# A change to a kernel

A Trainium2 kernel in raw Bass for eight cores. Each change is traced through the code before it is run; then its result is given, and at the end why.

## The inputs

From the reference program:

~~~python
kernel_name = 'mk_dlrm_tower_d1_rec_r8_9563c3'
~~~

The reference program's inputs, by name, type and shape, before any split over the cores:

~~~text
dense_ctx: float32 [2048, 16]
ids: int32 [2048, 39]
tbl_0: float32 [125000, 16]
tbl_1: float32 [125000, 16]
tbl_2: float32 [1250, 16]
tbl_3: float32 [12500, 16]
tbl_4: float32 [12500, 16]
tbl_5: float32 [12500, 16]
tbl_6: float32 [1000, 16]
tbl_7: float32 [125000, 16]
tbl_8: float32 [12500, 16]
tbl_9: float32 [125000, 16]
tbl_10: float32 [1250, 16]
tbl_11: float32 [1250, 16]
tbl_12: float32 [125000, 16]
tbl_13: float32 [1250, 16]
tbl_14: float32 [12500, 16]
tbl_15: float32 [125000, 16]
tbl_16: float32 [1000, 16]
tbl_17: float32 [125000, 16]
tbl_18: float32 [1250, 16]
tbl_19: float32 [125000, 16]
tbl_20: float32 [125000, 16]
tbl_21: float32 [1000, 16]
tbl_22: float32 [1250, 16]
tbl_23: float32 [12500, 16]
tbl_24: float32 [12500, 16]
tbl_25: float32 [1250, 16]
tbl_26: float32 [12500, 16]
tbl_27: float32 [1250, 16]
tbl_28: float32 [1250, 16]
tbl_29: float32 [1000, 16]
tbl_30: float32 [1250, 16]
tbl_31: float32 [125000, 16]
tbl_32: float32 [1250, 16]
tbl_33: float32 [12500, 16]
tbl_34: float32 [1250, 16]
tbl_35: float32 [1000, 16]
tbl_36: float32 [1250, 16]
tbl_37: float32 [1250, 16]
tbl_38: float32 [125000, 16]
W_top1: float32 [272, 512]
b_top1: float32 [512]
W_top2: float32 [512, 256]
b_top2: float32 [256]
W_top3: float32 [256, 1]
L0_rec_w0: float32 [39, 39, 128]
L0_rec_w1: float32 [39, 64, 128]
L0_rec_w2: float32 [39, 64, 128]
L0_rec_b0: float32 [128]
L0_rec_b1: float32 [128]
L0_rec_b2: float32 [128]
~~~

## The kernel

This version passes the check below.

~~~python
from collections import namedtuple
from contextlib import ExitStack
import concourse.bass as bass
from concourse import mybir
F32 = mybir.dt.float32
F32R = mybir.dt.float32r
I32 = mybir.dt.int32
ALU = mybir.AluOpType
ACT = mybir.ActivationFunctionType
AX_X = mybir.AxisListType.X
CORES = 8
P = 128
FIELDS = 39
D = 16
S = 128
HALF = S // 2
ROWS = 256
CHUNKS = 16
CHUNK_ROWS = [ROWS // CHUNKS] * CHUNKS
ROW0 = [sum(CHUNK_ROWS[:c]) for c in range(CHUNKS)]
RW = CHUNK_ROWS[0]
W = RW * D
JT = 3
T0 = 7
ROWS0 = JT * FIELDS
LAST0 = (JT - 1) * FIELDS
PARTS0 = [range(0, 4), range(4, T0)]
XROWS = 64
TK = 20
GT = 5
PARTS = TK // GT
SPLIT = [3, 2, 3, 2]
MAX_SPLIT = max(SPLIT)
SPLITS = sum(SPLIT)
WHOLES = TK - SPLITS
SPLIT_TILES = [(layer, part * GT + at) for layer in (1, 2) for part in range(PARTS) for at in range(SPLIT[part])]
WHOLE_TILES = [(layer, part * GT + at) for layer in (1, 2) for part in range(PARTS) for at in range(SPLIT[part], GT)]
PRODS = 5
HIGHS = 5
LOWS = 5
AHEAD = 3
SLOTS = AHEAD * PARTS
LAG = 2
STEP = P // RW
LOOKUPS = -(-FIELDS // STEP)
N_LOOKUPS = CHUNKS * LOOKUPS
LOOKUP0 = [c * LOOKUPS for c in range(CHUNKS)]
AGAIN = -(-(JT * T0 - 1) // STEP)
GATHER_FIRST = 4
WARM = 16
Group = namedtuple("Group", "layer chunk part")
def lookups(c):
    return [(f0, min(STEP, FIELDS - f0)) for f0 in range(0, FIELDS, STEP)]
def sequence():
    order = [Group(0, 0, part) for part in range(len(PARTS0))]
    for c in range(CHUNKS):
        order += [Group(1, c, part) for part in range(PARTS)]
        if c + 1 < CHUNKS:
            order += [Group(0, c + 1, part) for part in range(len(PARTS0))]
        if c:
            order += [Group(2, c - 1, part) for part in range(PARTS)]
    return order + [Group(2, CHUNKS - 1, part) for part in range(PARTS)]
GROUPS = sequence()
INDEX = {g: n for n, g in enumerate(GROUPS)}
def first_of(layer, c):
    return INDEX[Group(layer, c, 0)]
def last_of(layer, c):
    return INDEX[Group(layer, c, (len(PARTS0) if layer == 0 else PARTS) - 1)]
SUBS = [n for n, g in enumerate(GROUPS) if g.layer]
SUB_OF = {n: s for s, n in enumerate(SUBS)}
def subs_until(n):
    return sum(m <= n for m in SUBS)
def tiles_in(g):
    return len(PARTS0[g.part]) if g.layer == 0 else GT
def split_at(layer, part):
    return (layer - 1) * SPLITS + sum(SPLIT[:part])
def whole_at(layer, part):
    return (layer - 1) * WHOLES + sum(GT - many for many in SPLIT[:part])
def build(nc, dense_t_in, ids, table, w0_fwd, w0_swp, w12, small, wt1, wt2, out):
    H1 = wt1.shape[1]
    H2 = wt2.shape[1]
    M1, M2 = H1 // P, H2 // P
    ctx = ExitStack()
    with ctx:
        def sb(name, shape, dt=F32):
            return ctx.enter_context(nc.sbuf_tensor(name, shape, dt))
        def bank(name):
            return ctx.enter_context(nc.psum_tensor(name, [P, 512], F32))
        def sem(name):
            return ctx.enter_context(nc.semaphore(name))
        x0_rows = nc.dram_tensor("x0_rows", (CHUNKS * XROWS * W,), F32, kind="Internal")
        w0_sb = sb("w0_sb", [P, T0, S])
        w_whole = sb("w_whole", [P, 2 * WHOLES, S])
        w_high = sb("w_high", [P, 2 * SPLITS, S], F32R)
        w_low = sb("w_low", [P, 2 * SPLITS, S], F32R)
        ids_sb = sb("ids_sb", [P, 2, N_LOOKUPS], I32)
        rows_sb = sb("rows_sb", [P, N_LOOKUPS], I32)
        emb = sb("emb", [P, N_LOOKUPS, D])
        pair0 = sb("pair0", [P, 2, T0, W])
        x0_three = sb("x0_three", [P, 2, W])
        xh = sb("xh", [P, SLOTS, GT, W])
        prod = sb("prod", [P, PRODS, GT, W])
        high = sb("high", [P, HIGHS, MAX_SPLIT, W], F32R)
        low = sb("low", [P, LOWS, MAX_SPLIT, W], F32R)
        direct01 = sb("direct01", [P, 2, W])
        direct2 = sb("direct2", [P, 2, W])
        sum01 = sb("sum01", [P, ROWS])
        sum2 = sb("sum2", [P, ROWS])
        small_sb = sb("small_sb", [P, small.shape[1]])
        dense_t = sb("dense_t", [D, ROWS])
        wt1_sb = sb("wt1_sb", [P, 2, H1])
        wt1d_sb = sb("wt1d_sb", [D, H1])
        wt2_sb = sb("wt2_sb", [P, M1, H2])
        h1 = sb("h1", [P, M1, ROWS])
        h2 = sb("h2", [P, M2, ROWS])
        y_sb = sb("y_sb", [1, ROWS])
        bias_sb = small_sb[:, 0:3]
        bt1_sb = small_sb[:, 3:3 + M1]
        bt2_sb = small_sb[:, 3 + M1:3 + M1 + M2]
        wt3_sb = small_sb[:, 3 + M1 + M2:3 + M1 + 2 * M2].unsqueeze(2)
        PIECES = 2
        stage = [xh[:, 2 * PARTS + i].rearrange("p t w -> p (t w)")[:, 0:SPLITS * S]
                 .rearrange("p (t s) -> p t s", s=S) for i in range(PIECES)]
        w0_swapped = prod[:, PRODS - 1].rearrange("p t w -> p (t w)")[:, 0:T0 * S].rearrange("p (t s) -> p t s", s=S)
        z0, z1, z2 = bank("z0"), bank("z1"), [bank("z2_even"), bank("z2_odd")]
        x0_ps = bank("x0_ps")
        xk1 = bank("xk1")
        xk2 = [bank("xk2_even"), bank("xk2_odd")]
        h1_ps = [b[:, 0:ROWS] for b in (z0, z1, xk1, x0_ps)]
        h2_ps = [b[:, 0:ROWS] for b in xk2]
        y_ps = z0[0:1, ROWS:2 * ROWS]
        s_ids = [sem(f"ids_loaded{i}") for i in range(2)]
        s_rows = sem("table_rows_ready")
        s_w0 = sem("w0_loaded")
        s_stage = [sem(f"w_stage_loaded{i}") for i in range(PIECES)]
        s_whole = sem("w_whole_loaded")
        s_small = sem("small_loaded")
        s_w0zero = sem("w0_zeroed")
        s_w0sum = sem("w0_summed")
        s_whigh = sem("w_high_ready")
        s_wlow = sem("w_low_ready")
        s_wzero = sem("w_whole_zeroed")
        s_gather = [sem(f"looked_up{c}") for c in range(CHUNKS)]
        s_x0 = [sem(f"x0_stored{i}") for i in range(2)]
        s_three = [sem(f"x0_three_loaded{i}") for i in range(2)]
        s_pair0 = [sem(f"pair0_loaded{i}") for i in range(2)]
        s_xh = [sem(f"xh_loaded{slot}") for slot in range(SLOTS)]
        s_x0ps = sem("x0_ps_ready")
        s_xk1 = sem("xk1_ready")
        s_xk2 = sem("xk2_ready")
        s_prod = sem("products_made")
        s_high = sem("highs_made")
        s_low = sem("lows_made")
        s_main = sem("groups_summed")
        s_lowsum = sem("lows_summed")
        s_z = [sem(f"z{layer}_read") for layer in range(3)]
        s_red01 = sem("direct01_reduced")
        s_red2 = sem("direct2_reduced")
        s_top = sem("top_weights_loaded")
        s_h1 = sem("h1_products")
        s_h1a = sem("h1_ready")
        s_h2 = sem("h2_products")
        s_h2a = sem("h2_ready")
        s_y = sem("y_products")
        s_ya = sem("y_ready")
        s_out = sem("out_stored")
        block = ctx.enter_context(nc.Block())
        def x0_at(c, field):
            return (c * XROWS + field) * W
        def xh_slot(c, part):
            return (c * PARTS + part) % SLOTS
        def xh_loads(c):
            return 2 * 16 * (c // AHEAD + 1)
        def z_of(layer, c):
            return (z0, z1, z2[c % 2])[layer][:, 0:W]
        def prod_tiles(n):
            g = GROUPS[n]
            return prod[0:ROWS0 if g.layer == 0 else P, n % PRODS, 0:tiles_in(g), :]
        def prod_sub(s):
            many = SPLIT[GROUPS[SUBS[s]].part]
            return prod[:, SUBS[s] % PRODS, 0:many, :]
        def high_sub(s):
            return high[:, s % HIGHS, 0:SPLIT[GROUPS[SUBS[s]].part], :]
        def low_sub(s):
            return low[:, s % LOWS, 0:SPLIT[GROUPS[SUBS[s]].part], :]
        def piece(i):
            return slice(i * SPLITS, (i + 1) * SPLITS)
        @block.sync
        def _(sp):
            for i, some in enumerate((slice(0, LOOKUPS), slice(LOOKUPS, N_LOOKUPS))):
                sp.dma_start(ids_sb[:, :, some], ids[:, :, some]).then_inc(s_ids[i], 16)
            def store_x0(c):
                sp.wait_ge(s_gather[c], 16 * LOOKUPS)
                full, used = LOOKUPS - 1, RW * lookups(c)[-1][1]
                for field, n0, n1, rows in ((0, 0, full, P), (0, full, LOOKUPS, used), (FIELDS, 0, AGAIN, P)):
                    sp.dma_start(bass.AP(x0_rows, x0_at(c, field) + n0 * P * D, [[D, rows], [P * D, n1 - n0], [1, D]]),
                                 emb[0:rows, LOOKUP0[c] + n0:LOOKUP0[c] + n1, :]).then_inc(s_x0[c % 2], 16)
            def wait_stored(c):
                sp.wait_ge(s_x0[c % 2], 16 * 3 * (c // 2 + 1))
            def load_pair0(c):
                wait_stored(c)
                if c >= 2:
                    sp.wait_ge(s_prod, last_of(0, c - 2) + 1)
                    sp.wait_ge(s_x0ps, c - 1)
                for j in range(JT):
                    sp.dma_start(x0_three[j * FIELDS:(j + 1) * FIELDS, c % 2, :],
                                 bass.AP(x0_rows, x0_at(c, 0), [[W, FIELDS], [1, W]])).then_inc(s_three[c % 2], 16)
                for j in range(JT):
                    sp.dma_start(pair0[j * FIELDS:(j + 1) * FIELDS, c % 2],
                                 bass.AP(x0_rows, x0_at(c, j * T0), [[W, FIELDS], [1, T0 * W]])
                                 ).then_inc(s_pair0[c % 2], 16)
            def load_xh(c, part):
                slot = xh_slot(c, part)
                for lo, field in ((0, 2 * part), (HALF, 2 * part + 1)):
                    sp.dma_start(xh[lo:lo + HALF, slot],
                                 bass.AP(x0_rows, x0_at(c, field * GT), [[0, HALF], [1, GT * W]])
                                 ).then_inc(s_xh[slot], 16)
            store_x0(0)
            for c in range(AHEAD):
                load_pair0(c)
                store_x0(c + 1)
                if c == AHEAD - 1:
                    sp.wait_ge(s_wlow, PIECES)
                for part in range(PARTS):
                    load_xh(c, part)
            sp.dma_start(wt1_sb[:], wt1[0:2 * P, :].rearrange("(k p) m -> p k m", p=P)).then_inc(s_top, 16)
            sp.dma_start(wt1d_sb[:], wt1[2 * P:2 * P + D, :]).then_inc(s_top, 16)
            sp.dma_start(wt2_sb[:], wt2.rearrange("(k p) m -> p k m", p=P)).then_inc(s_top, 16)
            for c in range(3, CHUNKS):
                load_pair0(c)
                if c + 1 < CHUNKS:
                    store_x0(c + 1)
                for part in range(PARTS):
                    sp.wait_ge(s_prod, INDEX[Group(2, c - AHEAD, part)] + 1)
                    load_xh(c, part)
            sp.wait_ge(s_ya, 1)
            sp.dma_start(out.rearrange("b o -> o b"), y_sb[:]).then_inc(s_out, 16)
            sp.wait_ge(s_out, 16)
        @block.gpsimd
        def _(pool):
            def look_up(at):
                pool.indirect_dma_start(emb[:, at, :], None, table,
                                        bass.IndirectOffsetOnAxis(ap=rows_sb[:, at:at + 1], axis=0)
                                        ).then_inc(s_gather[at // LOOKUPS], 16)
            for i, some in enumerate((slice(0, LOOKUPS), slice(LOOKUPS, N_LOOKUPS))):
                pool.wait_ge(s_ids[i], 16)
                pool.tensor_tensor(rows_sb[:, some], ids_sb[:, 0, some], ids_sb[:, 1, some], ALU.add).then_inc(s_rows, 1)
                pool.wait_ge(s_rows, i + 1)
                for n in range(some.start, min(some.stop, GATHER_FIRST * LOOKUPS)):
                    look_up(n)
            at = GATHER_FIRST * LOOKUPS
            for s in range(len(SUBS)):
                pool.wait_ge(s_high, s + 1)
                if s >= LOWS:
                    pool.wait_ge(s_lowsum, s - LOWS + 1)
                pool.tensor_tensor(low_sub(s), prod_sub(s), high_sub(s).bitcast(F32), ALU.subtract).then_inc(s_low, 1)
                if at < N_LOOKUPS and s % (2 * PARTS) < LOOKUPS:
                    look_up(at)
                    at += 1
        @block.scalar
        def _(act):
            act.dma_start(w0_sb[0:ROWS0], w0_fwd).then_inc(s_w0, 16)
            act.dma_start(w0_swapped[0:ROWS0], w0_swp).then_inc(s_w0, 16)
            act.wait_ge(s_x0[0], 16 * 3)
            for i in range(PIECES):
                act.dma_start(stage[i], w12[:, piece(i), :]).then_inc(s_stage[i], 16)
            act.dma_start(small_sb[:], small).then_inc(s_small, 16)
            act.dma_start(dense_t[:], dense_t_in).then_inc(s_small, 16)
            act.dma_start(w_whole[:], w12[:, 2 * SPLITS:2 * TK, :]).then_inc(s_whole, 16)
            for i in range(PIECES):
                act.wait_ge(s_stage[i], 16)
                act.activation(w_high[:, piece(i), :], stage[i], ACT.Copy).then_inc(s_whigh, 1)
            act.wait_ge(s_small, 2 * 16)
            def relu(dst, layer, c, lo, hi):
                return act.activation(dst, z_of(layer, c)[lo:hi], ACT.Relu, bias=bias_sb[lo:hi, layer:layer + 1])
            def copy_x0(c):
                act.wait_ge(s_three[c % 2], 16 * JT * (c // 2 + 1))
                if c:
                    act.wait_ge(s_prod, last_of(0, c - 1) + 1)
                act.activation(x0_ps[0:ROWS0, 0:W], x0_three[0:ROWS0, c % 2, :], ACT.Copy).then_inc(s_x0ps, 1)
            def activate0(c):
                act.wait_ge(s_main, last_of(0, c) + 1)
                if c:
                    act.wait_ge(s_prod, last_of(1, c - 1) + 1)
                relu(xk1[0:HALF, 0:W], 0, c, 0, HALF)
                relu(xk1[HALF:S, 0:W], 0, c, 0, HALF).then_inc(s_xk1, 1)
                if c >= 2:
                    act.wait_ge(s_red01, c - 1)
                relu(direct01[0:HALF, c % 2, :], 0, c, HALF, S).then_inc(s_z[0], 1)
            def activate1(c):
                act.wait_ge(s_lowsum, subs_until(last_of(1, c)))
                if c >= 2:
                    act.wait_ge(s_prod, last_of(2, c - 2) + 1)
                relu(xk2[c % 2][0:HALF, 0:W], 1, c, 0, HALF)
                relu(xk2[c % 2][HALF:S, 0:W], 1, c, 0, HALF).then_inc(s_xk2, 1)
                relu(direct01[HALF:S, c % 2, :], 1, c, HALF, S).then_inc(s_z[1], 1)
            def activate2(c):
                act.wait_ge(s_lowsum, subs_until(last_of(2, c)))
                if c >= 2:
                    act.wait_ge(s_red2, c - 1)
                relu(direct2[:, c % 2, :], 2, c, 0, S).then_inc(s_z[2], 1)
            copy_x0(0)
            for n, g in enumerate(GROUPS):
                if g.layer:
                    s = SUB_OF[n]
                    act.wait_ge(s_prod, n + 1)
                    if s >= HIGHS:
                        act.wait_ge(s_main, SUBS[s - HIGHS] + 1)
                        act.wait_ge(s_low, s - HIGHS + 1)
                    act.activation(high_sub(s), prod_sub(s), ACT.Copy).then_inc(s_high, 1)
                for c in range(CHUNKS):
                    if c and n == first_of(0, c) - 3:
                        copy_x0(c)
                    if n == min(last_of(0, c) + LAG, first_of(1, c) - 1):
                        activate0(c)
                    if n == min(last_of(1, c) + LAG + 2, first_of(2, c) - 1):
                        activate1(c)
                    if n == min(last_of(2, c) + LAG + 2, len(GROUPS) - 1):
                        activate2(c)
            for m in range(M1):
                act.wait_ge(s_h1, m + 1)
                act.activation(h1[:, m, :], h1_ps[m], ACT.Relu, bias=bt1_sb[:, m:m + 1]).then_inc(s_h1a, 1)
            for m in range(M2):
                act.wait_ge(s_h2, m + 1)
                act.activation(h2[:, m, :], h2_ps[m], ACT.Relu, bias=bt2_sb[:, m:m + 1]).then_inc(s_h2a, 1)
            act.wait_ge(s_y, 1)
            act.activation(y_sb[:], y_ps, ACT.Copy).then_inc(s_ya, 1)
        @block.vector
        def _(dve):
            dve.wait_ge(s_w0, 32)
            dve.memset(w0_swapped[0:FIELDS, 0, :], 0.0).then_inc(s_w0zero, 1)
            dve.wait_ge(s_w0zero, 1)
            dve.tensor_tensor(w0_sb[0:ROWS0], w0_sb[0:ROWS0], w0_swapped[0:ROWS0], ALU.add).then_inc(s_w0sum, 1)
            for i in range(PIECES):
                dve.wait_ge(s_whigh, i + 1)
                dve.tensor_tensor(w_low[:, piece(i), :], stage[i], w_high[:, piece(i), :].bitcast(F32),
                                  ALU.subtract).then_inc(s_wlow, 1)
            dve.wait_ge(s_whole, 16)
            for layer in (1, 2):
                dve.memset(w_whole[HALF:P, layer * WHOLES - 1, :], 0.0).then_inc(s_wzero, 1)
            dve.wait_ge(s_w0sum, 1)
            def multiply(n):
                g = GROUPS[n]
                many = tiles_in(g)
                if g.layer == 0:
                    dve.wait_ge(s_pair0[g.chunk % 2], 16 * JT * (g.chunk // 2 + 1))
                    dve.wait_ge(s_x0ps, g.chunk + 1)
                    tiles = PARTS0[g.part]
                    rows, one = ROWS0, pair0[0:ROWS0, g.chunk % 2, tiles[0]:tiles[0] + many, :]
                    other = x0_ps[0:ROWS0, 0:W]
                else:
                    slot = xh_slot(g.chunk, g.part)
                    rows, one = P, xh[:, slot]
                    dve.wait_ge(s_xh[slot], xh_loads(g.chunk))
                    dve.wait_ge((None, s_xk1, s_xk2)[g.layer], g.chunk + 1)
                    other = (None, xk1, xk2[g.chunk % 2])[g.layer][:, 0:W]
                if n >= PRODS:
                    dve.wait_ge(s_main, n - PRODS + 1)
                    if subs_until(n - PRODS):
                        dve.wait_ge(s_low, subs_until(n - PRODS))
                dve.tensor_tensor(prod_tiles(n), one, other.unsqueeze(1).broadcast_to([rows, many, W]),
                                  ALU.mult).then_inc(s_prod, 1)
            def reduce01(c):
                dve.wait_ge(s_z[0], c + 1)
                dve.wait_ge(s_z[1], c + 1)
                dve.tensor_reduce(sum01[:, ROW0[c]:ROW0[c] + RW],
                                  direct01[:, c % 2, :].rearrange("s (b d) -> s b d", d=D), AX_X, ALU.add
                                  ).then_inc(s_red01, 1)
            def reduce2(c):
                dve.wait_ge(s_z[2], c + 1)
                dve.tensor_reduce(sum2[:, ROW0[c]:ROW0[c] + RW],
                                  direct2[:, c % 2, :].rearrange("s (b d) -> s b d", d=D), AX_X, ALU.add
                                  ).then_inc(s_red2, 1)
            for n in range(len(GROUPS)):
                multiply(n)
                for c in range(CHUNKS):
                    if n == min(last_of(1, c) + LAG + 5, len(GROUPS) - 1):
                        reduce01(c)
                    if n == min(last_of(2, c) + LAG + 5, len(GROUPS) - 1):
                        reduce2(c)
        @block.tensor
        def _(pe):
            def sum_main(n):
                g = GROUPS[n]
                acc = z_of(g.layer, g.chunk)
                first = g.part == 0
                free = g.chunk - 1 if g.layer == 2 else g.chunk
                if first and free > 0:
                    pe.wait_ge(s_z[g.layer], free)
                pe.wait_ge(s_prod, n + 1)
                if g.layer == 0:
                    for at, t in enumerate(PARTS0[g.part]):
                        rows = LAST0 if t == T0 - 1 else ROWS0
                        mm = pe.matmul(acc, w0_sb[0:rows, t, :], prod_tiles(n)[0:rows, at, :],
                                       start=first, stop=t == T0 - 1)
                        first = False
                    mm.then_inc(s_main, 1)
                    return
                many = GT - SPLIT[g.part]
                if g.layer == 1 and g.chunk == 0 and first:
                    pe.wait_ge(s_wzero, 2)
                    pe.wait_ge(s_wlow, PIECES)
                for at in range(many):
                    pe.matmul(acc, w_whole[:, whole_at(g.layer, g.part) + at, :],
                              prod_tiles(n)[:, SPLIT[g.part] + at, :], start=first, stop=False)
                    first = False
                s = SUB_OF[n]
                pe.wait_ge(s_high, s + 1)
                for at in range(SPLIT[g.part]):
                    for w in (w_high, w_low):
                        mm = pe.matmul(acc, w[:, split_at(g.layer, g.part) + at, :], high_sub(s)[:, at, :],
                                       start=False, stop=False)
                mm.then_inc(s_main, 1)
            def sum_lows(n):
                g = GROUPS[n]
                if g.layer == 0:
                    return
                s = SUB_OF[n]
                pe.wait_ge(s_low, s + 1)
                for at in range(SPLIT[g.part]):
                    mm = pe.matmul(z_of(g.layer, g.chunk), w_high[:, split_at(g.layer, g.part) + at, :],
                                   low_sub(s)[:, at, :], start=False,
                                   stop=g.part == PARTS - 1 and at == SPLIT[g.part] - 1)
                mm.then_inc(s_lowsum, 1)
            def mlp_dense():
                pe.wait_ge(s_small, 2 * 16)
                pe.wait_ge(s_top, 3 * 16)
                pe.wait_ge(s_z[0], CHUNKS)
                pe.wait_ge(s_z[1], CHUNKS)
                for m in range(M1):
                    pe.matmul(h1_ps[m], wt1d_sb[:, m * P:(m + 1) * P], dense_t[:], start=True, stop=False)
            pe.wait_ge(s_x0[0], 16 * 3)
            pe.wait_ge(s_whigh, 1)
            for _ in range(WARM):
                pe.matmul(z1[:], w_high[:, 0, :], w_high[:, 0:4, :], start=True, stop=True)
            pe.wait_ge(s_w0sum, 1)
            for n, g in enumerate(GROUPS):
                if n == first_of(2, CHUNKS - 1):
                    for late in range(n - LAG, n):
                        sum_lows(late)
                    mlp_dense()
                sum_main(n)
                if n >= LAG and not first_of(2, CHUNKS - 1) <= n < first_of(2, CHUNKS - 1) + LAG:
                    sum_lows(n - LAG)
            for late in range(len(GROUPS) - LAG, len(GROUPS)):
                sum_lows(late)
            pe.wait_ge(s_red01, CHUNKS)
            for m in range(M1):
                pe.matmul(h1_ps[m], wt1_sb[:, 0, m * P:(m + 1) * P], sum01[:], start=False, stop=False)
            pe.wait_ge(s_red2, CHUNKS)
            for m in range(M1):
                cols = slice(m * P, (m + 1) * P)
                pe.matmul(h1_ps[m], wt1_sb[:, 1, cols], sum2[:], start=False, stop=True).then_inc(s_h1, 1)
            for m in range(M2):
                for k in range(M1):
                    pe.wait_ge(s_h1a, k + 1)
                    mm = pe.matmul(h2_ps[m], wt2_sb[:, k, m * P:(m + 1) * P], h1[:, k, :],
                                   start=k == 0, stop=k == M1 - 1)
                mm.then_inc(s_h2, 1)
            for k in range(M2):
                pe.wait_ge(s_h2a, k + 1)
                mm = pe.matmul(y_ps, wt3_sb[:, k, :], h2[:, k, :], start=k == 0, stop=k == M2 - 1)
            mm.then_inc(s_y, 1)
def kernel(**inputs):
    import numpy as np
    import concourse.bacc as bacc
    from concourse.bass_utils import run_bass_kernel_spmd
    inputs = {name: np.ascontiguousarray(a) for name, a in inputs.items()}
    tables = [inputs[f"tbl_{f}"] for f in range(FIELDS)]
    starts = np.cumsum([0] + [t.shape[0] for t in tables[:-1]])
    batch_row = np.zeros((P, N_LOOKUPS), np.int64)
    field = np.zeros((P, N_LOOKUPS), np.int64)
    for c in range(CHUNKS):
        for n, (f0, many) in enumerate(lookups(c)):
            p = np.arange(P) % (CHUNK_ROWS[c] * many)
            batch_row[:, LOOKUP0[c] + n] = ROW0[c] + p % CHUNK_ROWS[c]
            field[:, LOOKUP0[c] + n] = f0 + p // CHUNK_ROWS[c]
    i = np.arange(ROWS0)
    t = np.arange(T0)
    here = np.broadcast_to((i % FIELDS)[:, None], (ROWS0, T0))
    there = (here + T0 * (i // FIELDS)[:, None] + t[None, :]) % FIELDS
    w0 = inputs["L0_rec_w0"]
    h = 2 * GT * (np.arange(TK) // GT) + np.arange(TK) % GT + GT * (np.arange(P) // HALF)[:, None]
    tile_row = np.minimum(h, FIELDS - 1) * HALF + np.arange(P)[:, None] % HALF
    tiles = {layer: inputs[f"L0_rec_w{layer}"].reshape(FIELDS * HALF, S)[tile_row] for layer in (1, 2)}
    w12 = np.stack([tiles[layer][:, t] for layer, t in SPLIT_TILES + WHOLE_TILES], axis=1)
    offsets = starts[field].astype(inputs["ids"].dtype)
    shared = {
        "table": np.concatenate(tables, axis=0),
        "w0_fwd": np.ascontiguousarray(w0[here, there]),
        "w0_swp": np.ascontiguousarray(w0[there, here]),
        "w12": np.ascontiguousarray(w12),
        "small": np.ascontiguousarray(np.concatenate([inputs[name].reshape(-1, P) for name in (
            "L0_rec_b0", "L0_rec_b1", "L0_rec_b2", "b_top1", "b_top2", "W_top3")]).T),
        **{name: inputs[name] for name in ("W_top1", "W_top2")},
    }
    maps = []
    for core in range(CORES):
        own = slice(core * ROWS, (core + 1) * ROWS)
        maps.append({"dense_t": np.ascontiguousarray(inputs["dense_ctx"][own].T),
                     "ids": np.stack([inputs["ids"][own][batch_row, field], offsets], axis=1), **shared})
    nc = bacc.Bacc("TRN2", target_bir_lowering=False, num_devices=CORES)
    aps = [nc.dram_tensor(f"in_{name}_dram", a.shape, mybir.dt.from_np(a.dtype), kind="ExternalInput").ap()
           for name, a in maps[0].items()]
    out = nc.dram_tensor("out_0_dram", (ROWS, 1), F32, kind="ExternalOutput").ap()
    build(nc, *aps, out)
    r = run_bass_kernel_spmd(nc, [{f"in_{name}_dram": a for name, a in m.items()} for m in maps],
                             core_ids=list(range(CORES)))
    return np.concatenate([r.results[core]["out_0_dram"] for core in range(CORES)], axis=0)
~~~

## The check

Each version is built for the chip and then run in the instruction-level simulator with its race detector on. The run must end, and the outputs must be finite and agree with the reference within bounds. A version can fail by a data race, a semaphore race, a deadlock, NaN or inf, wrong values, a read of memory that it has not written, or a refusal by the build. The simulator fills memory that was never written with NaN and refuses most reads of bytes that still belong to an earlier tile. The race detector takes semaphore waits and drains, with what follows from them, as order. Queue order serves between TensorE's matmuls and transposes, except in the row-tile case below; on another engine it does not order a compute instruction's write after an earlier compute instruction's read, whatever the distance. It also counts as data races, when nothing orders them, two engines on one PSUM bank and 32-partition quadrant, reads included; two matmuls from different row tiles of one tiling mode into one bank and quadrant; and two Pool instructions in which different Q7 cores both read or both write the same 16 partitions, the cores being counted from each operand's start partition. A wait on an engine's compute instruction covers its earlier compute instructions. Most reads of SBUF or PSUM bytes last written under another tensor's name are refused, padding included.

## Change 1, to the kernel above

~~~diff
--- before.py
+++ after.py
@@ -39,6 +39,7 @@
 HIGHS = 5
 LOWS = 5
 AHEAD = 3
+FILLS = PARTS * GT // 2
 SLOTS = AHEAD * PARTS
 LAG = 2
 STEP = P // RW
@@ -46,18 +47,25 @@
 N_LOOKUPS = CHUNKS * LOOKUPS
 LOOKUP0 = [c * LOOKUPS for c in range(CHUNKS)]
 AGAIN = -(-(JT * T0 - 1) // STEP)
-GATHER_FIRST = 4
-WARM = 16
+GATHER_FIRST = 3
+WARM = 3
+TOP_AT = 9
 Group = namedtuple("Group", "layer chunk part")
 def lookups(c):
     return [(f0, min(STEP, FIELDS - f0)) for f0 in range(0, FIELDS, STEP)]
+SEL0 = STEP * LOOKUPS
+SEL_W = HALF + FIELDS + SEL0
+PICK_W = FIELDS + (JT - 1) * T0 + T0 - 1
+PAIRED = HALF + FIELDS
 def sequence():
     order = [Group(0, 0, part) for part in range(len(PARTS0))]
     for c in range(CHUNKS):
         order += [Group(1, c, part) for part in range(PARTS)]
         if c + 1 < CHUNKS:
             order += [Group(0, c + 1, part) for part in range(len(PARTS0))]
-        if c:
+        if c == 0:
+            order += [Group(2, 0, part) for part in range(PARTS)]
+        if c > 1:
             order += [Group(2, c - 1, part) for part in range(PARTS)]
     return order + [Group(2, CHUNKS - 1, part) for part in range(PARTS)]
 GROUPS = sequence()
@@ -76,7 +84,7 @@
     return (layer - 1) * SPLITS + sum(SPLIT[:part])
 def whole_at(layer, part):
     return (layer - 1) * WHOLES + sum(GT - many for many in SPLIT[:part])
-def build(nc, dense_t_in, ids, table, w0_fwd, w0_swp, w12, small, wt1, wt2, out):
+def build(nc, dense_t_in, ids, table, sel, w0_fwd, w0_swp, w12, small, wt1, wt2, out):
     H1 = wt1.shape[1]
     H2 = wt2.shape[1]
     M1, M2 = H1 // P, H2 // P
@@ -111,9 +119,13 @@
         wt1_sb = sb("wt1_sb", [P, 2, H1])
         wt1d_sb = sb("wt1d_sb", [D, H1])
         wt2_sb = sb("wt2_sb", [P, M1, H2])
-        h1 = sb("h1", [P, M1, ROWS])
-        h2 = sb("h2", [P, M2, ROWS])
-        y_sb = sb("y_sb", [1, ROWS])
+        sel_sb = sb("sel_sb", [P, SEL_W + PICK_W + RW])
+        pick = sb("pick", [PAIRED, PICK_W], F32R)
+        x0_two = sb("x0_two", [PAIRED, W], F32R)
+        h1 = pair0[:, 0, 0:M1, :]
+        h2 = pair0[:, 0, M1:M1 + M2, :]
+        y_sb = pair0[0:1, 1, 0, :]
+        own_row = sel_sb[:, SEL_W + PICK_W:]
         bias_sb = small_sb[:, 0:3]
         bt1_sb = small_sb[:, 3:3 + M1]
         bt2_sb = small_sb[:, 3 + M1:3 + M1 + M2]
@@ -121,11 +133,16 @@
         PIECES = 2
         stage = [xh[:, 2 * PARTS + i].rearrange("p t w -> p (t w)")[:, 0:SPLITS * S]
                  .rearrange("p (t s) -> p t s", s=S) for i in range(PIECES)]
+        placed = xh[:, PARTS]
         w0_swapped = prod[:, PRODS - 1].rearrange("p t w -> p (t w)")[:, 0:T0 * S].rearrange("p (t s) -> p t s", s=S)
-        z0, z1, z2 = bank("z0"), bank("z1"), [bank("z2_even"), bank("z2_odd")]
-        x0_ps = bank("x0_ps")
-        xk1 = bank("xk1")
-        xk2 = [bank("xk2_even"), bank("xk2_odd")]
+        z0, z1, x0_ps, xk1 = bank("z0"), bank("z1"), bank("x0_ps"), bank("xk1")
+        late = ctx.enter_context(nc.psum_tensor("z2_xk2", [P, 4 * 512], F32))
+        z2 = [late[:, i * 512:(i + 1) * 512] for i in range(2)]
+        xk2 = [late[:, i * 512:(i + 1) * 512] for i in range(2, 4)]
+        fill_ps = [b[:, 0:2 * W] for b in (x0_ps, z1, xk1, z2[0], z2[1], xk2[0], xk2[1])]
+        FILL_BANK = [0, 1, 2, 3, 4, 5, 6, 0, 3, 4]
+        FIRST_FILLS = 3
+        first_pairs = late[0:ROWS0, 0:T0 * W].rearrange("p (t w) -> p t w", w=W)
         h1_ps = [b[:, 0:ROWS] for b in (z0, z1, xk1, x0_ps)]
         h2_ps = [b[:, 0:ROWS] for b in xk2]
         y_ps = z0[0:1, ROWS:2 * ROWS]
@@ -133,7 +150,18 @@
         s_rows = sem("table_rows_ready")
         s_w0 = sem("w0_loaded")
         s_stage = [sem(f"w_stage_loaded{i}") for i in range(PIECES)]
-        s_whole = sem("w_whole_loaded")
+        s_whole = [sem(f"w_whole_loaded{layer}") for layer in (1, 2)]
+        s_sel = sem("sel_loaded")
+        s_pick = sem("pick_ready")
+        s_gather0 = [sem(f"looked_up0_{n}") for n in range(LOOKUPS)]
+        s_placed = sem("lookups_placed")
+        s_x0col = sem("x0_columns")
+        s_x0high = sem("x0_high_ready")
+        s_x0low = sem("x0_low_ready")
+        s_spread = sem("first_pairs_spread")
+        s_three0 = sem("first_x0_three_ready")
+        s_fillps = sem("xh_spread")
+        s_fill = sem("xh_filled")
         s_small = sem("small_loaded")
         s_w0zero = sem("w0_zeroed")
         s_w0sum = sem("w0_summed")
@@ -170,7 +198,9 @@
         def xh_slot(c, part):
             return (c * PARTS + part) % SLOTS
         def xh_loads(c):
-            return 2 * 16 * (c // AHEAD + 1)
+            return 2 * 16 * (c // AHEAD + (c % AHEAD > 0))
+        def loads_of(c):
+            return (c + 1) // 2
         def z_of(layer, c):
             return (z0, z1, z2[c % 2])[layer][:, 0:W]
         def prod_tiles(n):
@@ -189,6 +219,16 @@
         def _(sp):
             for i, some in enumerate((slice(0, LOOKUPS), slice(LOOKUPS, N_LOOKUPS))):
                 sp.dma_start(ids_sb[:, :, some], ids[:, :, some]).then_inc(s_ids[i], 16)
+            sp.wait_ge(s_ids[0], 16)
+            sp.dma_start(w0_sb[0:ROWS0], w0_fwd).then_inc(s_w0, 16)
+            sp.dma_start(w0_swapped[0:ROWS0], w0_swp).then_inc(s_w0, 16)
+            for n in range(LOOKUPS):
+                sp.wait_ge(s_gather0[n], 16)
+            for i in range(PIECES):
+                sp.dma_start(stage[i], w12[:, piece(i), :]).then_inc(s_stage[i], 16)
+                sp.dma_start(w_whole[:, i * WHOLES:(i + 1) * WHOLES, :],
+                             w12[:, 2 * SPLITS + i * WHOLES:2 * SPLITS + (i + 1) * WHOLES, :]
+                             ).then_inc(s_whole[i], 16)
             def store_x0(c):
                 sp.wait_ge(s_gather[c], 16 * LOOKUPS)
                 full, used = LOOKUPS - 1, RW * lookups(c)[-1][1]
@@ -196,12 +236,13 @@
                     sp.dma_start(bass.AP(x0_rows, x0_at(c, field) + n0 * P * D, [[D, rows], [P * D, n1 - n0], [1, D]]),
                                  emb[0:rows, LOOKUP0[c] + n0:LOOKUP0[c] + n1, :]).then_inc(s_x0[c % 2], 16)
             def wait_stored(c):
-                sp.wait_ge(s_x0[c % 2], 16 * 3 * (c // 2 + 1))
+                sp.wait_ge(s_x0[c % 2], 16 * 3 * loads_of(c))
             def load_pair0(c):
                 wait_stored(c)
                 if c >= 2:
                     sp.wait_ge(s_prod, last_of(0, c - 2) + 1)
-                    sp.wait_ge(s_x0ps, c - 1)
+                    if c > 2:
+                        sp.wait_ge(s_x0ps, c - 2)
                 for j in range(JT):
                     sp.dma_start(x0_three[j * FIELDS:(j + 1) * FIELDS, c % 2, :],
                                  bass.AP(x0_rows, x0_at(c, 0), [[W, FIELDS], [1, W]])).then_inc(s_three[c % 2], 16)
@@ -215,17 +256,15 @@
                     sp.dma_start(xh[lo:lo + HALF, slot],
                                  bass.AP(x0_rows, x0_at(c, field * GT), [[0, HALF], [1, GT * W]])
                                  ).then_inc(s_xh[slot], 16)
-            store_x0(0)
-            for c in range(AHEAD):
+            store_x0(1)
+            for c in range(1, AHEAD):
                 load_pair0(c)
                 store_x0(c + 1)
+                sp.wait_ge(s_x0col, 1)
                 if c == AHEAD - 1:
                     sp.wait_ge(s_wlow, PIECES)
                 for part in range(PARTS):
                     load_xh(c, part)
-            sp.dma_start(wt1_sb[:], wt1[0:2 * P, :].rearrange("(k p) m -> p k m", p=P)).then_inc(s_top, 16)
-            sp.dma_start(wt1d_sb[:], wt1[2 * P:2 * P + D, :]).then_inc(s_top, 16)
-            sp.dma_start(wt2_sb[:], wt2.rearrange("(k p) m -> p k m", p=P)).then_inc(s_top, 16)
             for c in range(3, CHUNKS):
                 load_pair0(c)
                 if c + 1 < CHUNKS:
@@ -233,15 +272,19 @@
                 for part in range(PARTS):
                     sp.wait_ge(s_prod, INDEX[Group(2, c - AHEAD, part)] + 1)
                     load_xh(c, part)
+                if c == TOP_AT:
+                    sp.dma_start(wt1_sb[:], wt1[0:2 * P, :].rearrange("(k p) m -> p k m", p=P)).then_inc(s_top, 16)
+                    sp.dma_start(wt1d_sb[:], wt1[2 * P:2 * P + D, :]).then_inc(s_top, 16)
+                    sp.dma_start(wt2_sb[:], wt2.rearrange("(k p) m -> p k m", p=P)).then_inc(s_top, 16)
             sp.wait_ge(s_ya, 1)
-            sp.dma_start(out.rearrange("b o -> o b"), y_sb[:]).then_inc(s_out, 16)
+            sp.dma_start(out.rearrange("b o -> o b"), y_sb).then_inc(s_out, 16)
             sp.wait_ge(s_out, 16)
         @block.gpsimd
         def _(pool):
             def look_up(at):
                 pool.indirect_dma_start(emb[:, at, :], None, table,
                                         bass.IndirectOffsetOnAxis(ap=rows_sb[:, at:at + 1], axis=0)
-                                        ).then_inc(s_gather[at // LOOKUPS], 16)
+                                        ).then_inc(s_gather[at // LOOKUPS] if at >= LOOKUPS else s_gather0[at], 16)
             for i, some in enumerate((slice(0, LOOKUPS), slice(LOOKUPS, N_LOOKUPS))):
                 pool.wait_ge(s_ids[i], 16)
                 pool.tensor_tensor(rows_sb[:, some], ids_sb[:, 0, some], ids_sb[:, 1, some], ALU.add).then_inc(s_rows, 1)
@@ -259,24 +302,31 @@
                     at += 1
         @block.scalar
         def _(act):
-            act.dma_start(w0_sb[0:ROWS0], w0_fwd).then_inc(s_w0, 16)
-            act.dma_start(w0_swapped[0:ROWS0], w0_swp).then_inc(s_w0, 16)
-            act.wait_ge(s_x0[0], 16 * 3)
-            for i in range(PIECES):
-                act.dma_start(stage[i], w12[:, piece(i), :]).then_inc(s_stage[i], 16)
+            act.dma_start(sel_sb[:], sel).then_inc(s_sel, 16)
             act.dma_start(small_sb[:], small).then_inc(s_small, 16)
             act.dma_start(dense_t[:], dense_t_in).then_inc(s_small, 16)
-            act.dma_start(w_whole[:], w12[:, 2 * SPLITS:2 * TK, :]).then_inc(s_whole, 16)
-            for i in range(PIECES):
+            act.wait_ge(s_sel, 16)
+            act.activation(pick[:], sel_sb[0:PAIRED, SEL_W:SEL_W + PICK_W], ACT.Copy).then_inc(s_pick, 1)
+            def fill(i):
+                act.wait_ge(s_fillps, i + 1)
+                act.activation(xh[:, 0:PARTS].rearrange("p s t w -> p (s t w)")[:, 2 * i * W:2 * (i + 1) * W],
+                               fill_ps[FILL_BANK[i]], ACT.Copy).then_inc(s_fill, 1)
+            def split_weights(i):
                 act.wait_ge(s_stage[i], 16)
                 act.activation(w_high[:, piece(i), :], stage[i], ACT.Copy).then_inc(s_whigh, 1)
+            act.wait_ge(s_x0col, 1)
+            act.activation(x0_two[:], z1[0:PAIRED, 0:W], ACT.Copy).then_inc(s_x0high, 1)
+            act.wait_ge(s_spread, 1)
+            act.activation(x0_three[0:ROWS0, 0, :], x0_ps[0:ROWS0, 0:W], ACT.Copy).then_inc(s_three0, 1)
+            for i in range(FIRST_FILLS):
+                fill(i)
+            split_weights(0)
             act.wait_ge(s_small, 2 * 16)
             def relu(dst, layer, c, lo, hi):
                 return act.activation(dst, z_of(layer, c)[lo:hi], ACT.Relu, bias=bias_sb[lo:hi, layer:layer + 1])
             def copy_x0(c):
-                act.wait_ge(s_three[c % 2], 16 * JT * (c // 2 + 1))
-                if c:
-                    act.wait_ge(s_prod, last_of(0, c - 1) + 1)
+                act.wait_ge(s_three[c % 2], 16 * JT * loads_of(c))
+                act.wait_ge(s_prod, last_of(0, c - 1) + 1)
                 act.activation(x0_ps[0:ROWS0, 0:W], x0_three[0:ROWS0, c % 2, :], ACT.Copy).then_inc(s_x0ps, 1)
             def activate0(c):
                 act.wait_ge(s_main, last_of(0, c) + 1)
@@ -299,7 +349,6 @@
                 if c >= 2:
                     act.wait_ge(s_red2, c - 1)
                 relu(direct2[:, c % 2, :], 2, c, 0, S).then_inc(s_z[2], 1)
-            copy_x0(0)
             for n, g in enumerate(GROUPS):
                 if g.layer:
                     s = SUB_OF[n]
@@ -309,10 +358,15 @@
                         act.wait_ge(s_low, s - HIGHS + 1)
                     act.activation(high_sub(s), prod_sub(s), ACT.Copy).then_inc(s_high, 1)
                 for c in range(CHUNKS):
-                    if c and n == first_of(0, c) - 3:
+                    if c and n == first_of(0, c) - (3 if c > 1 else 1):
                         copy_x0(c)
                     if n == min(last_of(0, c) + LAG, first_of(1, c) - 1):
                         activate0(c)
+                        if c == 0:
+                            for i in range(FIRST_FILLS, FILLS):
+                                fill(i)
+                    if c == 0 and n == last_of(1, 0):
+                        split_weights(1)
                     if n == min(last_of(1, c) + LAG + 2, first_of(2, c) - 1):
                         activate1(c)
                     if n == min(last_of(2, c) + LAG + 2, len(GROUPS) - 1):
@@ -324,34 +378,56 @@
                 act.wait_ge(s_h2, m + 1)
                 act.activation(h2[:, m, :], h2_ps[m], ACT.Relu, bias=bt2_sb[:, m:m + 1]).then_inc(s_h2a, 1)
             act.wait_ge(s_y, 1)
-            act.activation(y_sb[:], y_ps, ACT.Copy).then_inc(s_ya, 1)
+            act.activation(y_sb, y_ps, ACT.Copy).then_inc(s_ya, 1)
         @block.vector
         def _(dve):
+            def place(n):
+                rows = P if n < LOOKUPS - 1 else RW * lookups(0)[-1][1]
+                dve.wait_ge(s_gather0[n], 16)
+                dve.tensor_tensor(placed[0:rows, n, :].rearrange("p (b d) -> p b d", d=D),
+                                  emb[0:rows, n, :].unsqueeze(1).broadcast_to([rows, RW, D]),
+                                  own_row[0:rows].unsqueeze(2).broadcast_to([rows, RW, D]), ALU.mult
+                                  ).then_inc(s_placed, 1)
+            def low_weights(i):
+                dve.wait_ge(s_whigh, i + 1)
+                dve.tensor_tensor(w_low[:, piece(i), :], stage[i], w_high[:, piece(i), :].bitcast(F32),
+                                  ALU.subtract).then_inc(s_wlow, 1)
+                dve.wait_ge(s_whole[i], 16)
+                dve.memset(w_whole[HALF:P, (i + 1) * WHOLES - 1, :], 0.0).then_inc(s_wzero, 1)
+            dve.wait_ge(s_sel, 16)
+            for n in range(LOOKUPS - 1):
+                place(n)
             dve.wait_ge(s_w0, 32)
             dve.memset(w0_swapped[0:FIELDS, 0, :], 0.0).then_inc(s_w0zero, 1)
             dve.wait_ge(s_w0zero, 1)
             dve.tensor_tensor(w0_sb[0:ROWS0], w0_sb[0:ROWS0], w0_swapped[0:ROWS0], ALU.add).then_inc(s_w0sum, 1)
-            for i in range(PIECES):
-                dve.wait_ge(s_whigh, i + 1)
-                dve.tensor_tensor(w_low[:, piece(i), :], stage[i], w_high[:, piece(i), :].bitcast(F32),
-                                  ALU.subtract).then_inc(s_wlow, 1)
-            dve.wait_ge(s_whole, 16)
-            for layer in (1, 2):
-                dve.memset(w_whole[HALF:P, layer * WHOLES - 1, :], 0.0).then_inc(s_wzero, 1)
+            place(LOOKUPS - 1)
+            dve.wait_ge(s_x0high, 1)
+            dve.tensor_tensor(x0_two[HALF:PAIRED], z1[HALF:PAIRED, 0:W], x0_two[HALF:PAIRED].bitcast(F32),
+                              ALU.subtract).then_inc(s_x0low, 1)
             dve.wait_ge(s_w0sum, 1)
             def multiply(n):
                 g = GROUPS[n]
                 many = tiles_in(g)
-                if g.layer == 0:
-                    dve.wait_ge(s_pair0[g.chunk % 2], 16 * JT * (g.chunk // 2 + 1))
-                    dve.wait_ge(s_x0ps, g.chunk + 1)
+                if g.layer == 0 and g.chunk == 0:
+                    dve.wait_ge(s_spread, 2 + g.part)
+                    dve.wait_ge(s_three0, 1)
+                    tiles = PARTS0[g.part]
+                    rows, one = ROWS0, first_pairs[:, tiles[0]:tiles[0] + many, :]
+                    other = x0_three[0:ROWS0, 0, :]
+                elif g.layer == 0:
+                    dve.wait_ge(s_pair0[g.chunk % 2], 16 * JT * loads_of(g.chunk))
+                    dve.wait_ge(s_x0ps, g.chunk)
                     tiles = PARTS0[g.part]
                     rows, one = ROWS0, pair0[0:ROWS0, g.chunk % 2, tiles[0]:tiles[0] + many, :]
                     other = x0_ps[0:ROWS0, 0:W]
                 else:
                     slot = xh_slot(g.chunk, g.part)
                     rows, one = P, xh[:, slot]
-                    dve.wait_ge(s_xh[slot], xh_loads(g.chunk))
+                    if g.chunk:
+                        dve.wait_ge(s_xh[slot], xh_loads(g.chunk))
+                    else:
+                        dve.wait_ge(s_fill, -(-GT * (g.part + 1) // 2))
                     dve.wait_ge((None, s_xk1, s_xk2)[g.layer], g.chunk + 1)
                     other = (None, xk1, xk2[g.chunk % 2])[g.layer][:, 0:W]
                 if n >= PRODS:
@@ -373,6 +449,10 @@
                                   ).then_inc(s_red2, 1)
             for n in range(len(GROUPS)):
                 multiply(n)
+                if n == last_of(0, 0):
+                    low_weights(0)
+                if n == last_of(1, 0):
+                    low_weights(1)
                 for c in range(CHUNKS):
                     if n == min(last_of(1, c) + LAG + 5, len(GROUPS) - 1):
                         reduce01(c)
@@ -397,9 +477,9 @@
                     mm.then_inc(s_main, 1)
                     return
                 many = GT - SPLIT[g.part]
-                if g.layer == 1 and g.chunk == 0 and first:
-                    pe.wait_ge(s_wzero, 2)
-                    pe.wait_ge(s_wlow, PIECES)
+                if g.chunk == 0 and first:
+                    pe.wait_ge(s_wzero, g.layer)
+                    pe.wait_ge(s_wlow, g.layer)
                 for at in range(many):
                     pe.matmul(acc, w_whole[:, whole_at(g.layer, g.part) + at, :],
                               prod_tiles(n)[:, SPLIT[g.part] + at, :], start=first, stop=False)
@@ -429,17 +509,51 @@
                 pe.wait_ge(s_z[1], CHUNKS)
                 for m in range(M1):
                     pe.matmul(h1_ps[m], wt1d_sb[:, m * P:(m + 1) * P], dense_t[:], start=True, stop=False)
-            pe.wait_ge(s_x0[0], 16 * 3)
-            pe.wait_ge(s_whigh, 1)
-            for _ in range(WARM):
-                pe.matmul(z1[:], w_high[:, 0, :], w_high[:, 0:4, :], start=True, stop=True)
+            def picked(first, pattern):
+                return bass.AP(pick, first, [[PICK_W, PAIRED]] + pattern)
+            def spread(dst, first, pattern):
+                return pe.matmul(dst, picked(first, pattern), x0_two[:], start=True, stop=True)
+            def fill(i):
+                for at in range(2):
+                    part, t = divmod(2 * i + at, GT)
+                    mm = spread(fill_ps[FILL_BANK[i]][:, at * W:(at + 1) * W], 2 * part * GT + t,
+                                [[GT if 2 * part * GT + t + GT < FIELDS else 0, 2], [0, HALF]])
+                mm.then_inc(s_fillps, 1)
+            pe.wait_ge(s_pick, 1)
+            for n in range(LOOKUPS):
+                for _ in range(WARM):
+                    pe.matmul(xk1[0:PICK_W, 0:8 * PICK_W].rearrange("p (i c) -> p i c", i=8), pick[:],
+                              pick[:].unsqueeze(1).broadcast_to([PAIRED, 8, PICK_W]), start=True, stop=True)
+                pe.wait_ge(s_placed, n + 1)
+                rows = P if n < LOOKUPS - 1 else RW * lookups(0)[-1][1]
+                mm = pe.matmul(z1[0:PAIRED, 0:W], sel_sb[0:rows, SEL0 - n * STEP:SEL0 - n * STEP + PAIRED],
+                               placed[0:rows, n, :], start=n == 0, stop=n == LOOKUPS - 1)
+            mm.then_inc(s_x0col, 1)
+            pe.wait_ge(s_x0low, 1)
+            spread(x0_ps[0:ROWS0, 0:W], 0, [[0, JT], [1, FIELDS]]).then_inc(s_spread, 1)
+            for tiles in PARTS0:
+                for t in tiles:
+                    mm = spread(first_pairs[:, t, :], t, [[T0, JT], [1, FIELDS]])
+                mm.then_inc(s_spread, 1)
+            for i in range(FIRST_FILLS):
+                if FILL_BANK[i] == 0:
+                    pe.wait_ge(s_three0, 1)
+                fill(i)
             pe.wait_ge(s_w0sum, 1)
+            for part in range(len(PARTS0)):
+                sum_main(part)
+                for i in range(FIRST_FILLS + 2 * part, FIRST_FILLS + 2 * (part + 1)):
+                    fill(i)
+            for i in range(FIRST_FILLS + 2 * len(PARTS0), FILLS):
+                pe.wait_ge(s_fill, FILL_BANK.index(FILL_BANK[i]) + 1)
+                fill(i)
             for n, g in enumerate(GROUPS):
                 if n == first_of(2, CHUNKS - 1):
                     for late in range(n - LAG, n):
                         sum_lows(late)
                     mlp_dense()
-                sum_main(n)
+                if n > last_of(0, 0):
+                    sum_main(n)
                 if n >= LAG and not first_of(2, CHUNKS - 1) <= n < first_of(2, CHUNKS - 1) + LAG:
                     sum_lows(n - LAG)
             for late in range(len(GROUPS) - LAG, len(GROUPS)):
@@ -485,8 +599,17 @@
     tiles = {layer: inputs[f"L0_rec_w{layer}"].reshape(FIELDS * HALF, S)[tile_row] for layer in (1, 2)}
     w12 = np.stack([tiles[layer][:, t] for layer, t in SPLIT_TILES + WHOLE_TILES], axis=1)
     offsets = starts[field].astype(inputs["ids"].dtype)
+    sel = np.zeros((P, SEL_W + PICK_W + RW), np.float32)
+    at = np.arange(P) // RW
+    sel[np.arange(P), SEL0 + at] = 1
+    sel[np.arange(P), SEL0 + HALF + at] = 1
+    for first in (0, HALF):
+        for col in range(PICK_W):
+            sel[first + col % FIELDS, SEL_W + col] = 1
+    sel[np.arange(P), SEL_W + PICK_W + np.arange(P) % RW] = 1
     shared = {
         "table": np.concatenate(tables, axis=0),
+        "sel": sel,
         "w0_fwd": np.ascontiguousarray(w0[here, there]),
         "w0_swp": np.ascontiguousarray(w0[there, here]),
         "w12": np.ascontiguousarray(w12),
~~~

### Trace

**Step 1. Hunks in order.**
- Constants: `FILLS = 10`, `GATHER_FIRST = 3`, `WARM = 3`, `SEL0 = 40`, `SEL_W = 143`, `PICK_W = 59`, `PAIRED = 103`; `sequence()` moves layer 2 of chunk 0 ahead of layer 1 of chunk 1.
- SBUF: adds `sel_sb`, `pick`, `x0_two`; `h1`, `h2`, `y_sb` become views of `pair0`; `placed` is `xh` slot 4.
- PSUM: `z2` and `xk2` become one four-bank tensor `late`; `fill_ps` covers seven banks; `first_pairs` views `late`.
- Semaphores: per-layer `s_whole`, new `s_gather0`, `s_placed`, `s_x0col`, `s_x0high`, `s_x0low`, `s_spread`, `s_three0`, `s_fillps`, `s_fill`.
- SP: loads the `w12` weights after the first lookups; chunk 0 no longer goes through DRAM; top weights load at chunk 9.
- Pool: chunk 0 lookups increment `s_gather0`.
- ACT: makes `pick`, `x0_two`, the first `x0_three`, and ten fills of `xh` slots 0-3; weight splits are spread out.
- DVE: `place`, low parts, `low_weights` after groups 1 and 5; chunk 0 reads `first_pairs`.
- PE: warm matmuls into `xk1`, column selection into `z1`, spreads, fills.
- Host: `sel`.

**Step 2. Selection values.** For lookup n, the weights are columns 40-8n to 143-8n of `sel`. A row with at = p//16 has ones at 40+at and 104+at, so the outputs are 8n+at and 64+8n+at. At n=0 these are 0-7 and 64-71; at n=2, 16-23 and 80-87; at n=4, with 112 rows, 32-38 and 96-102. `own_row` keeps the own batch column. Rows 39-63 of `z1` get zeros, so `x0_two` is finite throughout.

**Step 3. Pick patterns.** `pick` has ones at rows col%39 and 64+col%39, so each spread adds high and low parts. For `first_pairs`, column t+7j+i stays at or below 6+14+38 = 58, inside 59. The last fill, i=9, gives part 3, t=3 and 4: starts 33 and 34, with second halves at 38 and, since 39 is not below 39, step 0. The upper half of weight tile 19 is zeroed by the `w_whole` memset. Values close. The stationary patterns have repeated and odd-length columns in F32R; the Trainium skill does not say that these are refused.

**Step 4. Space.** New SBUF is 872+236+1024 bytes per partition and 4096+2048+1024 goes away, so use falls. PSUM is four banks plus four. The warm output is 472 columns, within a bank, and every fill matmul is 256 columns in one bank.

**Step 5. First spread.** PE waits `s_x0low`; that follows ACT's and DVE's reads of `z1`. The x0 spread raises `s_spread` to 1, tiles 0-3 to 2 and tiles 4-6 to 3. Tiles 0-3 occupy the two `z2` banks and tiles 4-6 the two `xk2` banks, so `dve.wait_ge(s_spread, 2 + g.part)` keeps DVE off banks that PE is still writing. A second `start=True` in a bank clears bits, not data, per the Trainium skill's PSUM page. That place is sound.

**Step 6. PE fills.** Fill 0 into `x0_ps` waits `s_three0`. Fill 1 into `z1` follows `s_x0low`. Fill 2 goes into `xk1`, touched before only by warm matmuls. Fills 3 and 4 follow `s_prod >= 1` in `sum_main(0)`; fills 5 and 6 follow `s_prod >= 2`. Fills 7, 8, 9 reuse banks 0, 3, 4 and wait `s_fill` 1, 4, 5. All matmul writes are ordered after the previous reads.

**Step 7. What ACT itself writes after it has read.** Three kinds of bank are both drained by `fill` and later written by ACT: `x0_ps`, `xk2`, `xk1`.
- `x0_ps`: `copy_x0(1)` runs at n = 6-1 = 5, after ACT's `act.wait_ge(s_prod, n + 1)` with 6. `multiply(5)` waited `s_fill >= 10`, so all fills are covered.
- `xk2`: `activate1(0)` runs at n = min(9, 7) = 7, later still, and is covered by the same wait.
- `xk1`: fill 2 reads `fill_ps[2]`, all 512 columns of `xk1`, and raises `s_fill` to 3. `activate0(0)` runs at n = min(3, 1) = 1 and issues `relu(xk1[0:HALF, 0:W], 0, c, 0, HALF)`.

Is that write ordered after fill 2's read? Its only wait is `act.wait_ge(s_main, last_of(0, c) + 1)`, value 2, since `if c:` skips the `s_prod` wait.

**Step 8. Following s_main = 2 backwards.** It comes from `sum_main(1)`, which waits `s_prod >= 2`. `multiply(1)` waits `s_spread >= 3` and `s_three0 >= 1`; `s_three0` is raised by the ACT copy *before* fill 0. Neither it nor `multiply(0)` waits `s_fill`. PE's first `s_fill` wait is before fill 7, after `sum_main(1)`. DVE's first is `multiply(2)`, value 3, which itself needs `s_xk1`. DVE's `s_whigh` wait, which would cover fill 2 as an earlier ACT instruction, is in `low_weights(0)`, after `multiply(1)` has already incremented. ACT's own waits in between (`s_stage[0]`, `s_small`) come from DMAs whose issue does not depend on fills. Thus no chain contains fill 2's completion.

Both instructions are on ACT, and the check states that queue order outside TensorE does not order a write after an earlier read, whatever the distance. The bytes overlap: partitions 0-63, columns 0-255 of `xk1`. This is a data race.

**Step 9. Remaining progress.** Could something stop earlier? `s_wlow` 1 follows `multiply(1)`, `s_wlow` 2 follows `multiply(5)` with ACT's `split_weights(1)` at n=5; layer 2 first needs it at group 8. Chunk 3 lookups ride on Pool steps s=0-4, groups 2-5 and 8, none of which needs `load_xh(2)`, so SP's `store_x0(3)` is reached. Middle trip: chunk 4's lookups end at s=12, group L1 of chunk 2, loaded already. `xh_loads` gives 1, 1, 1, 2 loads for c=1, 2, 3, 4, and `loads_of` gives 1, 1, 2 for c=1, 2, 3, agreeing with chunk 0's absence. No deadlock appears.

**Step 10. End views.** `h1`, `h2`, `y_sb` lie in `pair0`, six of seven tiles in buffer 0 and one row in buffer 1; their writes follow `s_h1` and `s_y`, behind all `s_prod` work. They are the same tensor by name. Closed.

**Step 11. Weighing.** Values, space, slots and progress hold on the printed lines. The unordered pair is ACT's fill 2 read of `xk1` and `activate0(0)`'s write there; it is independent of timing because no semaphore path joins them, and it is met in the first chunk. The residual doubt is a builder rule on F32R patterns, which no printed line decides. The forecast is a data race on `xk1`.

Verdict before the run: it fails with a data race (chance of passing: 22 in 100).

### Result

The version was refused by the build.

~~~text
AssertionError: matmul: the stationary operand (lhsT) lowers to [[59, 103], [0, 3], [1, 39]], which must be a [K, M] pattern with exactly one free dimension (got 3 dims including the partition dim); slice or rearrange lhsT so its free dims merge (the compiler back end: "RHS AP can only have one free dimension")
  line 629, in kernel: build(nc, *aps, out)
  line 461, in build: @block.tensor
  line 533, in _: spread(x0_ps[0:ROWS0, 0:W], 0, [[0, JT], [1, FIELDS]]).then_inc(s_spread, 1)
  line 515, in spread: return pe.matmul(dst, picked(first, pattern), x0_two[:], start=True, stop=True)
~~~

## Trying a fix

The message says that a stationary operand may have exactly one free dimension. `spread(x0_ps[0:ROWS0, 0:W], 0, [[0, JT], [1, FIELDS]])` gives [0, 3] and [1, 39], which cannot merge. The change's `picked` set this off; the pair spreads, [[7, 3], [1, 39]], and the fills, [[5, 2], [0, 64]], have the same slip. A repair can supply every selection as adjacent columns: 117 + 7·117 + 20·128 = 3496. `low` holds 5·3·256 = 3840 F32R columns and stands unused until Pool follows `s_high` 1, which ACT raises only after its wait for `s_fillps` 10; so it can hold them without new space. Steps 7 and 8 also name an unordered pair, ACT's read of `xk1` in fill 2 and its write in `activate0(0)`, which a wait on `s_fill` closes.

~~~diff
--- before.py
+++ after.py
@@ -121,5 +121,6 @@
         wt2_sb = sb("wt2_sb", [P, M1, H2])
         sel_sb = sb("sel_sb", [P, SEL_W + PICK_W + RW])
-        pick = sb("pick", [PAIRED, PICK_W], F32R)
+        picks = low[0:PAIRED].rearrange("p s t w -> p (s t w)")
+        FILL0 = (1 + T0) * ROWS0
         x0_two = sb("x0_two", [PAIRED, W], F32R)
         h1 = pair0[:, 0, 0:M1, :]
@@ -307,5 +308,14 @@
             act.dma_start(dense_t[:], dense_t_in).then_inc(s_small, 16)
             act.wait_ge(s_sel, 16)
-            act.activation(pick[:], sel_sb[0:PAIRED, SEL_W:SEL_W + PICK_W], ACT.Copy).then_inc(s_pick, 1)
+            def picked(first, pattern):
+                return bass.AP(sel_sb, SEL_W + first, [[SEL_W + PICK_W + RW, PAIRED]] + pattern)
+            act.activation(picks[:, 0:ROWS0].rearrange("p (j i) -> p j i", i=FIELDS),
+                           picked(0, [[0, JT], [1, FIELDS]]), ACT.Copy).then_inc(s_pick, 1)
+            act.activation(picks[:, ROWS0:FILL0].rearrange("p (t j i) -> p t j i", t=T0, i=FIELDS),
+                           picked(0, [[1, T0], [T0, JT], [1, FIELDS]]), ACT.Copy).then_inc(s_pick, 1)
+            for part in range(PARTS):
+                act.activation(picks[:, FILL0 + part * GT * P:FILL0 + (part + 1) * GT * P]
+                               .rearrange("p (t h i) -> p t h i", t=GT, i=HALF),
+                               picked(2 * part * GT, [[1, GT], [GT, 2], [0, HALF]]), ACT.Copy).then_inc(s_pick, 1)
             def fill(i):
                 act.wait_ge(s_fillps, i + 1)
@@ -331,4 +341,6 @@
             def activate0(c):
                 act.wait_ge(s_main, last_of(0, c) + 1)
+                if c == 0:
+                    act.wait_ge(s_fill, FIRST_FILLS)
                 if c:
                     act.wait_ge(s_prod, last_of(1, c - 1) + 1)
@@ -510,19 +522,15 @@
                 for m in range(M1):
                     pe.matmul(h1_ps[m], wt1d_sb[:, m * P:(m + 1) * P], dense_t[:], start=True, stop=False)
-            def picked(first, pattern):
-                return bass.AP(pick, first, [[PICK_W, PAIRED]] + pattern)
-            def spread(dst, first, pattern):
-                return pe.matmul(dst, picked(first, pattern), x0_two[:], start=True, stop=True)
+            def spread(dst, first, many):
+                return pe.matmul(dst, picks[:, first:first + many], x0_two[:], start=True, stop=True)
             def fill(i):
                 for at in range(2):
-                    part, t = divmod(2 * i + at, GT)
-                    mm = spread(fill_ps[FILL_BANK[i]][:, at * W:(at + 1) * W], 2 * part * GT + t,
-                                [[GT if 2 * part * GT + t + GT < FIELDS else 0, 2], [0, HALF]])
+                    mm = spread(fill_ps[FILL_BANK[i]][:, at * W:(at + 1) * W], FILL0 + (2 * i + at) * P, P)
                 mm.then_inc(s_fillps, 1)
-            pe.wait_ge(s_pick, 1)
+            pe.wait_ge(s_pick, 2 + PARTS)
             for n in range(LOOKUPS):
                 for _ in range(WARM):
-                    pe.matmul(xk1[0:PICK_W, 0:8 * PICK_W].rearrange("p (i c) -> p i c", i=8), pick[:],
-                              pick[:].unsqueeze(1).broadcast_to([PAIRED, 8, PICK_W]), start=True, stop=True)
+                    pe.matmul(xk1[0:PICK_W, 0:8 * PICK_W], picks[:, 0:PICK_W],
+                              picks[:, 0:8 * PICK_W], start=True, stop=True)
                 pe.wait_ge(s_placed, n + 1)
                 rows = P if n < LOOKUPS - 1 else RW * lookups(0)[-1][1]
@@ -531,8 +539,8 @@
             mm.then_inc(s_x0col, 1)
             pe.wait_ge(s_x0low, 1)
-            spread(x0_ps[0:ROWS0, 0:W], 0, [[0, JT], [1, FIELDS]]).then_inc(s_spread, 1)
+            spread(x0_ps[0:ROWS0, 0:W], 0, ROWS0).then_inc(s_spread, 1)
             for tiles in PARTS0:
                 for t in tiles:
-                    mm = spread(first_pairs[:, t, :], t, [[T0, JT], [1, FIELDS]])
+                    mm = spread(first_pairs[:, t, :], (1 + t) * ROWS0, ROWS0)
                 mm.then_inc(s_spread, 1)
             for i in range(FIRST_FILLS):
~~~

Every selection is now a plain slice of `low` with one free dimension, and no SBUF is added. The last upper half picks column 39, field 0, which meets a zeroed weight. PE's fill reads end before Pool's first write of `low`, through `s_fillps` and `s_high`. The added `s_fill` wait orders fill 2 before the `xk1` write. New risks are ACT's patterns of three free dimensions, one with step 0, and faults that the refusal hid. Chance of passing: 77 in 100.

The patched version passed the check.

The run confirms that every stationary operand now builds and that the check passes; it was not run on a chip. The patch cures the fault and keeps chunk 0 on chip. It gives up the small `pick`: ACT writes 3496 columns in six copies, and the warm matmuls wait for all six, though they read only columns that the first two write. No run tested the `s_fill` wait alone.

## Why change 1 failed

The deciding rule is the build's: outside the DoubleRow perf modes, a matmul's stationary operand must be a [K, M] pattern whose free dimensions merge into one. A moving operand may keep several. Before the change every stationary operand was a plain slice of one free run, such as `w_high[:, 0, :]` or `w0_sb[0:rows, t, :]`, so the rule was always met; the change's warm matmuls met it too, with the plain `pick[:]`.

The trace in hindsight. Step 3 went wrong. It computed the values of the patterns, then let them pass on the absence of a rule against them. It also put the doubt on repeats, odd length and F32R, not on the number of free dimensions, and step 11 kept that doubt only as a residue. Writing the operand out as a [step, count] list and setting it beside the passing kernel's stationary operands would have shown a new operand form.

The race of steps 7 and 8, fill 2's read of `xk1` against `activate0(0)`'s write, was not reached, since the build refused the version before any simulation. Its chain of waits recounts correctly. The patched version does not have it: `activate0` there issues `act.wait_ge(s_fill, FIRST_FILLS)` for chunk 0.

To carry over. Where a change feeds a matmul's stationary operand from a hand-built access pattern, or from a rearranged or broadcast view, lower the pattern to its [step, count] list and check that, outside the DoubleRow perf modes, everything after the partition merges into one free dimension; a broadcast that the moving operand is allowed is no evidence for the stationary one.
